# A change to a kernel

A Trainium2 kernel in raw Bass. Each change is traced through the code before it is run; then its result is given, and at the end why.

## The inputs

The reference program's inputs, by name, type and shape:

~~~text
x: float32 [6250, 128]
src: int32 [100000]
dst: int32 [100000]
edge_attr_128: float32 [100000, 128]
edge_attr_16: float32 [100000, 16]
edge_weight: float32 [100000]
L0_gnn_Wm1: float32 [306, 128]
L0_gnn_bm1: float32 [128]
L0_gnn_Wm2: float32 [128, 128]
L0_gnn_bm2: float32 [128]
L0_gnn_Wm3: float32 [128, 128]
L0_gnn_bm3: float32 [128]
L0_gnn_Wu1: float32 [256, 128]
L0_gnn_bu1: float32 [128]
L0_gnn_Wu2: float32 [128, 128]
L0_gnn_bu2: float32 [128]
L0_gnn_Wi1: float32 [128, 128]
L0_gnn_bi1: float32 [128]
L0_gnn_Wi2: float32 [128, 128]
L0_gnn_bi2: float32 [128]
L1_gnn_att_w: float32 [1, 384]
L1_gnn_att_b: float32 [1]
~~~

## The kernel

This version passes the check below. Parts that the changes do not touch are left out, as marked.

~~~python
import math
N, E, H = 6250, 100000, 128
P = 128
NB = 49
NP = NB * P
ME = 512
M = 196
LASTB = E - ME
DUP = M * ME - E
TR = 6400
K = 4
RAD = 50
GRP = 4
W = 78
TOP = NP - W
FULL = NB - 1
NE, NGP, NOD = 8, 6, 4
NRD, NVAL, NQW = 6, 3, 4
NWN, NO2, NPR = 4, 4, 2
NCT, NCO, NCP = 7, 6, 3
RC = H + 3
GROUPS = ((62, 6, 504, 408), (51, 5, 404, 324), (39, 4, 296, 232), (27, 3, 188, 148), (17, 2, 104, 80))
NG = len(GROUPS)
FIRST = [sum(q[0] for q in GROUPS[:i]) for i in range(NG)]
LAST = [sum(q[0] for q in GROUPS[:i + 1]) - 1 for i in range(NG)]
# ... lines 26 to 31 stand in the diff
    return next(i for i in range(NG) if m <= LAST[i])
def make_units():
    out = []
    for g, (_, k, _, _) in enumerate(GROUPS):
        nb = min(3, 6 // k)
        out += [(g, b, min(nb, NB - b), 0, k) for b in range(0, NB, nb)]
    return out
def make_nodes():
    done = [min(M, math.ceil(math.sqrt(2 * P * (j + 1) / N) * E / ME) + 2) for j in range(NPAIR - 2)] + [M, M]
# ... lines 41 to 45 left out
NDONE, NTICK = make_nodes()
# ... lines 47 to 58 left out
NQ, NM = P - W, N // (P - W)
NLK = 5
assert NQ * NM == N and NM <= P - 3
def limits():
    low = [2 * P * sum(1 for k in NDONE[:-2] if k <= m) for m in range(M)]
    high = [FREE - W if m < NFREE else 2 * EARLY * P - W if m < NEARLY else TOP for m in range(M)]
# ... lines 65 to 69 left out
def make_ticks():
    ticks = {}
    first = 0
    for g in range(NG):
        n = sum(1 for q in UNITS if q[0] == g) + (SKIP if g == 0 else 0)
        if g < NG - 1:
            a = max(LAST[g] + 7, RL + (BATCH[1][1] - BATCH[1][0] + 1) // 2 + 13)
            d = LAST[g + 1] + 7 - a
            for j in range(n):
                ticks.setdefault(a + j * d // n, []).append(first + j)
        else:
            ticks.setdefault(M + 5, []).extend(range(first, first + n + 2))
        first += n
# ... lines 83 to 87 left out
def make_fills():
    out = []
    for g, (_, k, mn, mnl) in enumerate(GROUPS):
        for r in range(mn, k * P, 28):
            out.append((g, 0, FULL, r, min(r + 28, k * P)))
        out.append((g, FULL, NB, mnl, k * P))
# ... lines 94 to 100 stand in the diff
    def __init__(self, e, met=(), base=()):
        self.e, self.met, self.base = e, dict(met), dict(base)
    def wait_ge(self, sem, value):
        if value > 0:
            value += self.base.get(sem.name, 0)
        if self.met.get(sem.name, 0) < value:
            self.e.wait_ge(sem, value)
            self.met[sem.name] = value
class Region:
    def __init__(self, t, size):
        self.t, self.size, self.off = t, size, 0
    def take(self, shape, dt, words):
        assert self.off + words <= self.size
        v = self.t[:, self.off:self.off + words]
        self.off += words
        if dt is not None:
            v = v.bitcast(dt)
        if len(shape) == 2:
            v = v.rearrange("p (a b) -> p a b", a=shape[0])
        if len(shape) == 3:
            v = v.rearrange("p (a b c) -> p a b c", a=shape[0], b=shape[1])
        return v
PRO = ("z0", "zx", "z1", "brow", "cst", "risrc", "ridst", "ld", "c0", "c1", "b3", "r0", "rt", "r1", "r2", "xt", "xtc",
       "r3", "bsr", "relrow", "rd", "rb", "rel", "flag", "c2", "wt", "c3", "wready", "pp", "pv", "qp", "qv", "tp", "tq",
       "acc0", "lim") + tuple(f"pt{i}" for i in range(6))
LAYER = (tuple(f"rb{i}" for i in range(3)) + tuple(f"qw{i}" for i in range(NQW)) + tuple(f"gp{i}" for i in range(NGP))
         + tuple(f"wb{i}" for i in range(4))
         + ("rsq", "rad", "oh", "od", "otd", "cnt", "h1p", "h1", "h2p", "h2", "w", "acch", "zacch", "rks", "rk", "rkm", "rkr",
# ... lines 129 to 138 left out
def gnn_kernel(nc, A, out):
# ... lines 140 to 142 left out
    f32, bf16, i32 = mybir.dt.float32, mybir.dt.bfloat16, mybir.dt.int32
    ALU, ACT, AX = mybir.AluOpType, mybir.ActivationFunctionType, mybir.AxisListType
    V, S, T, G, SP = nc.vector, nc.scalar, nc.tensor, nc.gpsimd, nc.sync
    COEFF = -0.5 / (10.0 / 49.0) ** 2
    ctx = ExitStack()
    with ctx:
# ... lines 149 to 154 left out
        def take(reg, shape, dt=f32):
            n = 1
            for k in shape:
                n *= k
            return reg.take(shape, None if dt == f32 else dt, n // 2 if dt == bf16 else n)
        s = {n: ctx.enter_context(nc.semaphore(n)) for n in PRO + LAYER + NODES + ROWS + REST}
        g = dict(zip(GENERAL, [s[n] for n in REST] + [s[n] for n in PRO if n in USED]))
        banks = [ctx.enter_context(nc.psum_tensor(f"bank{i}", [P, 512], f32)) for i in range(8)]
        rx, rt, ra = region("rx", 6400), region("rt", NP), region("ra", NB * (H + 2) + NP)
# ... lines 164 to 168 left out
        ident, iota = cst[:, 0:128], cst[:, 128:256]
        thr, wcol, dummy, noff, pcol, noffu, pcolk, onec = (cst[:, 256 + i:257 + i] for i in range(8))
# ... lines 171 to 174 left out
        lo = {k: sb("lo_" + k, [P, 4, M]) for k in "sd"}
        hi = {k: sb("hi_" + k, [P, 4, M]) for k in "sd"}
# ... lines 177 to 195 left out
        acc = sb("acc", [P, 3, NB])
# ... lines 197 to 202 left out
        ltb = sb("ltb", [P, P], bf16)
        okv = sb("okv", [P, 3 * NG + 3])
        okr = sb("okr", [1, 1], i32)
        ring = region("ring", 17408)
        zerof = rx.t[:, NB * H:(NB + 1) * H]
        ptab, qtab = dr("ptab", [NP, H]), dr("qtab", [NP, H])
        reld = dr("reld", [2 * P, ME], bf16)
        srcq = dr("srcq", [2 * P, ME], bf16)
        atab, btab = dr("atab", [NP]), dr("btab", [NP])
        bpar = dr("bpar", [NP, 3], bf16)
        gtab = [dr(f"gtab{i}", [NB * CAP[i] + (4 * P if i else RE * ME), RC]) for i in range(NG)]
        tabs = {k: [dr(f"tab_{k}{i}", [TR, H]) for i in range(K)] for k in ("s", "h", "d")}
        rows = take(ra, [2, 2, 512], i32)
        rlo, rhi = take(ra, [2, 512], i32), take(ra, [2, 512], i32)
# ... lines 217 to 220 left out
        ra.off = NB * (H + 2) + FREE
        brow, bres, bpart = take(ra, [3, H])[0:1], take(ra, [2, 3 * H])[0:1], take(ra, [3, 3 * H], bf16)[0:1]
        mn, mx, bs = take(ra, [2]), take(ra, [2]), take(ra, [2])
        bsr = take(ra, [2, P])
        ones1 = take(ra, [1])
        assert ra.off <= NB * (H + 2) + FREE + NGP * 4 * H
        ra.off = NB * (H + 2) + FREE + NGP * 4 * H
        relrow, qrow = [take(ra, [2, ME], bf16) for _ in range(2)]
        stp, stq = [[take(ring, [4, H]) for _ in range(13)] for _ in range(2)]
# ... lines 230 to 235 stand in the diff
        def doubled(t):
            return t[:, 0:DUP // P, M - 1], t[0:DUP % P, DUP // P:DUP // P + 1, M - 1]
        def prologue_sp(e):
            for j, nm in enumerate(("bm2", "bu1", "bi2")):
# ... lines 240 to 242 left out
            for _, name, u in SETS:
                for e0, n, p0, j in ((0, P, 0, 0), (P * ME, 67, 0, 1), (LASTB, 1, 67, 1)):
                    SP.dma_start(rows[p0:p0 + n, u, j, :], A[name][e0:e0 + n * ME].rearrange(
                        "(m e) -> m e", e=ME)).then_inc(s["ri" + name], 16)
# ... lines 247 to 256 left out
            SP.dma_start(attw[:, :, :].rearrange("p a f -> p (a f)"),
                         A["L1_gnn_att_w"].to_broadcast([P, 3 * H])).then_inc(s["ld"], 16)
            SP.dma_start(attb[:, :], A["L1_gnn_att_b"].rearrange("(o f) -> o f", o=1).to_broadcast(
# ... lines 260 to 264 left out
            for k in range(3):
                SP.dma_start(bias3[k:k + 1, :, :].rearrange("o a f -> o (a f)"), bpart[0:1, k, :]).then_inc(s["b3"], 16)
# ... lines 267 to 271 left out
            e.wait_ge(s["relrow"], 2)
            for n, m0 in SPANS:
                SP.dma_start(reld[m0:m0 + n, :], relrow[0:n, m0 // P, :]).then_inc(s["rd"], 16)
# ... lines 275 to 279 left out
            e.wait_ge(s["relrow"], 3)
            for n, m0 in SPANS:
                SP.dma_start(srcq[m0:m0 + n, :], qrow[0:n, m0 // P, :]).then_inc(s["rd"], 16)
# ... lines 283 to 287 left out
        def prologue_act(e):
# ... lines 289 to 296 left out
            for t in range(14):
                q = t
                if q < 13:
                    nq = min(4, NB - 4 * q)
                    e.wait_ge(s["xt"], q + 1)
                    S.copy(xT[:, 4 * q * P:(4 * q + nq) * P], banks[5 + q % 2][:, 0:nq * P]).then_inc(s["xtc"], 1)
# ... lines 303 to 313 left out
        def prologue_dve(e):
# ... lines 315 to 323 left out
            V.tensor_copy(iotab[:, :], iota).then_inc(s["c0"], 1)
# ... lines 325 to 334 left out
            for k, name, u in SETS:
                e.wait_ge(s["ri" + name], RI)
                e.wait_ge(s["r0"], 4 * u)
                V.tensor_single_scalar(rlo, rows[:, u], 127, ALU.bitwise_and).then_inc(s["r0"], 1)
                V.tensor_single_scalar(rhi, rows[:, u], 7, ALU.logical_shift_right).then_inc(s["r0"], 1)
                e.wait_ge(s["r0"], 4 * u + 2)
                e.wait_ge(s["rt"], 4 * u)
                V.tensor_copy(rlf, rlo).then_inc(s["r0"], 1)
                V.tensor_copy(rhf, rhi).then_inc(s["r0"], 1)
                for n, m0 in SPANS:
                    for dstc in (lo[k], hi[k]):
                        e.wait_ge(s["rt"], nt + 1)
                        V.tensor_copy(dstc[:, :, m0:m0 + n], banks[1 + nt % 4][:, :].rearrange(
                            "p (s m) -> p s m", s=4)[:, :, 0:n]).then_inc(s["r1"], 1)
                        nt += 1
            e.wait_ge(s["r1"], 8)
            V.scalar_tensor_tensor(out=mds0, in0=hi["s"][:, :, :], scalar=128.0, in1=lo["s"][:, :, :],
                                   op0=ALU.mult, op1=ALU.add).then_inc(s["r2"], 1)
            V.scalar_tensor_tensor(out=rel[:, :, :], in0=hi["d"][:, :, :], scalar=128.0, in1=lo["d"][:, :, :],
                                   op0=ALU.mult, op1=ALU.add).then_inc(s["r2"], 1)
            e.wait_ge(s["r2"], 1)
            V.tensor_copy(gis[:, :, :], mds0).then_inc(s["r2"], 1)
            e.wait_ge(s["r2"], 3)
            for t in (lo["s"], hi["s"], lo["d"], hi["d"]):
                for v in doubled(t):
                    V.memset(v, -1.0).then_inc(s["r2"], 1)
            V.tensor_scalar(ltb[:, :], iota, pcol, None, ALU.is_gt).then_inc(s["r2"], 1)
            V.tensor_reduce(mn, rows[:, 1], AX.X, ALU.min).then_inc(s["r3"], 1)
            V.tensor_reduce(mx, rows[:, 1], AX.X, ALU.max).then_inc(s["r3"], 1)
            e.wait_ge(s["r3"], 2)
            V.tensor_scalar(bs, mn, float(TOP), None, ALU.min).then_inc(s["r3"], 1)
            e.wait_ge(s["r3"], 3)
            V.tensor_copy(bsr, bs.rearrange("p (a o) -> p a o", o=1).to_broadcast([P, 2, P])).then_inc(s["r3"], 1)
            for j in range(2):
                V.tensor_scalar(relrow[:, j, :], rows[:, 1, j, :], bs[:, j:j + 1], None, ALU.subtract).then_inc(s["relrow"], 1)
            V.tensor_tensor(mx, mx, bs, ALU.subtract).then_inc(s["r3"], 1)
            e.wait_ge(s["r3"], 5)
            V.tensor_scalar(mx, mx, float(W - 1), None, ALU.is_gt).then_inc(s["bsr"], 1)
# ... lines 373 to 378 stand in the diff
            V.tensor_scalar(okv[0:1, 3 * NG:3 * NG + 1], banks[6][0:1, 256:257], 0.0, None, ALU.is_equal)
# ... lines 380 to 388 stand in the diff
            e.wait_ge(s["r0"], 10)
            V.tensor_copy(rlo, rlf).then_inc(s["r0"], 1)
            e.wait_ge(s["r0"], 11)
            V.tensor_single_scalar(rhi, rlo, 20, ALU.logical_shift_right).then_inc(s["r0"], 1)
            e.wait_ge(s["r0"], 12)
            V.tensor_copy(qrow, rhi).then_inc(s["relrow"], 1)
            e.wait_ge(s["b3"], 48)
# ... lines 396 to 398 left out
            V.tensor_copy(bm3r, bcol[:, 0:1].to_broadcast([P, H])).then_inc(s["c2"], 1)
# ... lines 400 to 406 left out
        def prologue_pe(e):
            nt = 0
            e.wait_ge(s["cst"], 16)
            for t in range(14):
                if t in (3, 6):
                    u = t // 6
                    e.wait_ge(s["r0"], 4 * u + 4)
                    for n, m0 in SPANS:
                        for srcr in (rlf, rhf):
                            e.wait_ge(s["r1"], nt - 3)
# ... lines 417 to 419 left out
                            i.then_inc(s["rt"], 1)
                            nt += 1
                q = t
                if q < 13:
                    e.wait_ge(s[f"pt{q // 3}"], 16)
                    e.wait_ge(s["zx"], 1)
                    e.wait_ge(s["xtc"], q - 1)
                    for j in range(min(4, NB - 4 * q)):
                        i = T.transpose(banks[5 + q % 2][:, j * P:(j + 1) * P], x_sb[:, 4 * q + j, :], ident)
                    i.then_inc(s["xt"], 1)
                q = t - 1
                if q >= 0:
                    e.wait_ge(s["pt5"], 16)
                    e.wait_ge(s["xtc"], q + 1)
# ... lines 434 to 439 left out
            e.wait_ge(s["bsr"], 1)
            e.wait_ge(s["z1"], 1)
            e.wait_ge(s["xtc"], 13)
            for j, (n, _) in enumerate(SPANS):
                T.matmul(banks[5][:, j * P:j * P + n], bsr[:, j, :], ident[:, 0:n], start=(j == 0), stop=True,
                         skip_group_check=True)
                T.matmul(banks[6][0:1, j * P:j * P + n], bs[:, j:j + 1], ident[:, 0:n], start=(j == 0), stop=True,
                         skip_group_check=True)
            for j in range(2):
                i = T.matmul(banks[6][0:1, 256:257], mx[:, j:j + 1], ones1, start=False, stop=(j == 1),
                             skip_group_check=True)
            i.then_inc(s["rb"], 1)
            e.wait_ge(s["r1"], 8)
# ... lines 453 to 471 left out
        def settled(e):
            e.wait_ge(s["r2"], 12)
# ... lines 474 to 480 left out
            e.wait_ge(s["b3"], 48)
            e.wait_ge(s["rd"], 64)
            e.wait_ge(s["xt"], 13)
# ... lines 484 to 562 left out
        iotap, attp = banks[0][:, 0:P], banks[0][:, P:2 * P]
        abp0, rlocp, rsump = banks[0][:, 2 * P:3 * P], banks[0][:, 2 * P:2 * P + NB], banks[0][:, 2 * P + 52:2 * P + 56]
        bwinp = banks[0][:, 3 * P:3 * P + W]
        rx.off = rt.off = ring.off = 0
        ra.off = NB * (H + 2) + FREE
        gp = [take(ra, [4, H]) for _ in range(NGP)]
        rad = [take(ra, [ME]) for _ in range(4)]
# ... lines 570 to 577 stand in the diff
        h1 = [take(ring, [ME]) for _ in range(2)]
        val = [take(ring, [4, H]) for _ in range(NVAL)]
        rtmp = take(ring, [4, NB])
        rtot = take(ring, [NB])
        gmm = take(ring, [3])
        drow, drow0 = take(ring, [4]), take(ring, [4])
        nu, nt_, nz, nr = [take(ring, [2, H]) for _ in range(4)]
        sqj, dotj = [[take(ring, [H]) for _ in range(2)] for _ in range(2)]
        ring.off -= 2 * H
        abq3 = take(ring, [H, 3], bf16)
        ring.off += 2 * H - 3 * H // 2
        abr = take(ring, [H])
        dearly = abr[:, 0:4 * RE].rearrange("p (s i) -> p s i", s=4)
        abq, abq0 = take(ring, [H]), take(ring, [H])
        rest0 = ring.off
        od2 = [take(ring, [4, W]) for _ in range(NO2)]
        prod = [take(ring, [4, H + W]) for _ in range(NPR)]
        bwin = [take(ring, [W]) for _ in range(NWN)]
# ... lines 596 to 601 stand in the diff
        def chunk(t, lag):
# ... lines 603 to 608 stand in the diff
            e.wait_ge(s["rp"], min(M, t - 1 - R0))
# ... lines 610 to 616 stand in the diff
                if NTICK[j] + k == t:
                    return j, PAIRS[j], len(PAIRS[j])
            return None, None, None
        def window(eng, m):
            return eng.value_load(baser[0:1, m:m + 1], min_val=0, max_val=TOP)
        def radial_load(e, q, wb, sem):
            for half in range(2):
                for c in range(2):
                    e0 = edge0(q * GRP + half * 2 + c)
                    SP.dma_start(wb[64 * half:64 * half + 64, c, :], A["edge_weight"][e0:e0 + ME].rearrange(
                        "(o e) -> o e", o=1).to_broadcast([64, ME])).then_inc(sem, 16)
# ... lines 628 to 630 left out
        def dist_load(e, i):
            e0 = edge0(i)
            SP.dma_start(rad[i % NRD][64:128, :], A["edge_weight"][e0:e0 + ME].rearrange("(o e) -> o e", o=1).to_broadcast(
                [64, ME])).then_inc(s[f"wb{i % 4}"], 16)
        def radial_exp(rd, wb):
            return S.activation(rd, wb, ACT.Exp, scale=COEFF)
# ... lines 637 to 648 left out
        def batch_act(e, t):
# ... lines 650 to 659 left out
            for b in blocks_of(u, k - 3):
                e.wait_ge(s["xn"], b + 1)
                e.wait_ge(s["sq"], b - 1)
                S.activation(sqj[b % 2], x_sb[:, b, :], ACT.Square, accum_out=nb[1][:, b:b + 1]).then_inc(s["sq"], 1)
# ... lines 664 to 667 left out
        def batch_dve(e, c, t):
# ... lines 669 to 679 left out
            for b in blocks_of(u, k - 3):
                e.wait_ge(s["xn"], b + 1)
                e.wait_ge(s["abw"], 48 * u)
                for j in range(2):
                    e.wait_ge(s["dots"], 2 * b + j - 1)
                    V.tensor_tensor_reduce(out=dotj[j], in0=x_sb[:, b, :], in1=attw[:, j, :], scale=1.0, scalar=0.0,
                                           op0=ALU.mult, op1=ALU.add, accum_out=ab[j][:, b:b + 1]).then_inc(s["dots"], 1)
# ... lines 687 to 739 left out
        def window_load(e, i):
            e.wait_ge(s["abw"], 48)
            e.wait_ge(s["dm"], i - NWN + 1)
            SP.dma_start(bwin[i % NWN], btab[bass.ds(window(SP, i), W)].rearrange("(o w) -> o w", o=1).to_broadcast(
                [P, W])).then_inc(s[f"wn{i % NWN}"], 16)
# ... lines 745 to 769 left out
        def rows_act(e, i):
            if 0 <= i < M:
# ... lines 772 to 774 left out
                if i < C1:
                    for n in range(4):
                        k = S.activation(prod[i % NPR][:, n, :], prod[i % NPR][:, n, :], ACT.Identity,
                                         accum_out=row[i % NE][:, n, H:H + 1])
# ... lines 779 to 788 left out
        def rows_read(e, r):
            i = r - 2 if r - 2 < RL - 1 else r - 3
            if 0 <= i < M and not (i == RL - 2 and r == RL + 1):
# ... lines 792 to 799 left out
                V.tensor_tensor(v, v, row_bank(i)[:, 256:256 + W], ALU.add).then_inc(s["acce"], 1)
        def rows_dve(e, r):
            i = r
            if 0 <= i < M:
# ... lines 804 to 806 left out
                V.tensor_tensor(od2[i % NO2], iotap[:, 0:W].rearrange("p (o b) -> p o b", o=1).to_broadcast([P, 4, W]),
                                rel[:, :, i:i + 1].to_broadcast([P, 4, W]), ALU.is_equal).then_inc(s["odr"], 1)
# ... lines 809 to 840 left out
        def layer_sp(e):
            settled(e)
            for k in range(NQW):
                SP.dma_start(qw[k][W:P, :], A["L0_gnn_Wm1"][256:256 + RAD, :]).then_inc(s[f"qw{k}"], 16)
            for t in TICKS:
                for i in duo_at(t, 1):
                    e.wait_ge(s["h1p"], i - NRD + 1)
# ... lines 848 to 850 left out
                if i is not None:
                    e.wait_ge(s["otd"], i - 2)
                    SP.dma_start(rb[i % 3][0:W].rearrange("p s e -> p (s e)"), reld[i:i + 1, :].to_broadcast([W, ME])).then_inc(
                        s[f"rb{i % 3}"], 16)
                i = chunk(t, 0)
                if i is not None:
                    e.wait_ge(s["h1p"], i - NQW + 1)
                    SP.dma_start(qw[i % NQW][0:W], qtab[bass.ds(window(SP, i), W), :]).then_inc(s[f"qw{i % NQW}"], 16)
                if 8 <= t < 8 + 2 * len(FILLS) and t % 2 == 0:
                    q, b0, b1, r0, r1 = FILLS[(t - 8) // 2]
                    e.wait_ge(s["pat"], 1)
                    SP.dma_start(
                        gtab[q][0:NB * CAP[q], :].rearrange("(b r) f -> b (r f)", r=CAP[q])[b0:b1, r0 * RC:r1 * RC].rearrange(
                            "b (r f) -> b r f", f=FILL * RC),
                        pat[0:b1 - b0, :].rearrange("p (o f) -> p o f", o=1).to_broadcast(
                            [b1 - b0, (r1 - r0) // FILL, FILL * RC])).then_inc(s["zf"], 16)
                if t == M + 4:
                    e.wait_ge(s["h1p"], M)
                    for b0, b1 in ZBLOCKS:
                        SP.dma_start(acce[:, b0 * P:b1 * P].rearrange("p (b f) -> p b f", f=H), zerof[:, 0:H].rearrange(
                            "p (o f) -> p o f", o=1).to_broadcast([P, b1 - b0, H])).then_inc(s["zacc"], 16)
                batch_sp(e, t)
                rows_sp(e, t - R0)
        def layer_pool(e):
            e.wait_ge(s["tp"], 13 * 16)
            e.wait_ge(s["r2"], 3)
            e.wait_ge(s["b3"], 48)
            e.wait_ge(s["rb"], 1)
            e.wait_ge(s["c1"], 5)
            e.wait_ge(s["r3"], 5)
# ... lines 881 to 890 left out
        def layer_act(e):
            settled(e)
            S.copy(acch.rearrange("p (b f) -> p b f", f=H), zerof.rearrange("p (o f) -> p o f", o=1).to_broadcast([P, NB, H]))
            S.copy(acce[:, 0:FREE].rearrange("p (b f) -> p b f", f=H), zerof.rearrange(
                "p (o f) -> p o f", o=1).to_broadcast([P, FREE // P, H])).then_inc(s["zacch"], 1)
            for t in TICKS:
                i = chunk(t, 5)
                if i is not None:
                    e.wait_ge(s["h2p"], i + 1)
                    e.wait_ge(s["w"], i - NVAL + 1)
                    S.activation(val[i % NVAL].rearrange("p s f -> p (s f)"), banks[(2, 6)[i % 2]][:, :], ACT.Silu).then_inc(
                        s["h2"], 1)
                for i in duo_at(t, 0):
                    v = rad[i % NRD][64:128, :]
                    e.wait_ge(s[f"wb{i % 4}"], 16 * (i // 4 + 1))
                    S.activation(v, v, ACT.Square, bias=noffu[64:128]).then_inc(s["rsq"], 1)
                for i in duo_at(t, -1):
                    v = rad[i % NRD][64:128, :]
                    e.wait_ge(s["rsq"], i + 1)
                    radial_exp(v, v).then_inc(s["rad"], 1)
                i = chunk(t, 3)
                if i is not None:
# ... lines 913 to 916 left out
                if j is not None:
# ... lines 918 to 922 left out
                if j is not None:
                    e.wait_ge(s["nz"], j + 1)
                    e.wait_ge(s["n1"], j)
                    S.activation(nu[:, 0:n, :], nz[:, 0:n, :], ACT.Silu).then_inc(s["nu"], 1)
                batch_act(e, t)
                rows_act(e, t - R0)
# ... lines 929 to 934 stand in the diff
            V.memset(pat, 0.0).then_inc(s["self"], 1)
            for r in row:
                V.memset(r[:, :, H + 1:H + 2], 1.0)
            for n in range(4):
                V.tensor_scalar(drow[:, n:n + 1], pcol, float(n * P + NB * CAP[NG - 1]), None, ALU.add)
                V.tensor_scalar(drow0[:, n:n + 1], pcol, float(n * P + NB * CAP[0]), None, ALU.add)
            V.memset(rtot, 0.0)
            for v in ohs:
# ... lines 943 to 945 left out
            V.scalar_tensor_tensor(out=dearly, in0=iota[:, 0:RE].rearrange("p (o i) -> p o i", o=1).to_broadcast([P, 4, RE]),
                                   scalar=float(ME), in1=drow0.rearrange("p (s o) -> p s o", o=1).to_broadcast([P, 4, RE]),
                                   op0=ALU.mult, op1=ALU.add).then_inc(s["idxe"], 1)
            V.memset(pos0[:, 0, :], 0.0).then_inc(s["rks"], 1)
            for n in range(1, 4):
                V.tensor_tensor(pos0[:, n, :], hi["s"][:, 0, :], hi["s"][:, n, :], ALU.is_equal).then_inc(s["rks"], 1)
            for j, (n, u) in enumerate(((2, 1), (3, 1), (3, 2))):
                v = rtmp.rearrange("p s b -> p (s b)")
                e.wait_ge(s["rks"], 4 + 2 * j)
                V.tensor_tensor(v, hi["s"][:, u, :], hi["s"][:, n, :], ALU.is_equal).then_inc(s["rks"], 1)
# ... lines 956 to 958 left out
            for q in range(NG):
                v = pos0[:, :, FIRST[q]:LAST[q] + 1]
                V.scalar_tensor_tensor(out=v, in0=hi["s"][:, :, FIRST[q]:LAST[q] + 1], scalar=float(CAP[q]), in1=v, op0=ALU.mult,
                                       op1=ALU.add).then_inc(s["rks"], 1)
            e.wait_ge(s["rks"], 10 + NG)
            for v, d in zip(doubled(pos0), (drow[:, 0:DUP // P], drow[0:DUP % P, DUP // P:DUP // P + 1])):
# ... lines 965 to 971 left out
            for t in TICKS:
                rows_read(e, t - R0)
                i = chunk(t, 8)
                if i is not None:
                    e.wait_ge(s["zacch"], 1)
                    e.wait_ge(s["acch"], i)
                    small_done(e, t)
                    v = acch[:, bass.ds(window(V, i), W)]
                    V.tensor_tensor(v, v, small_bank(t - 1)[:, 0:W], ALU.add).then_inc(s["acch"], 1)
                i = chunk(t, 2)
                if i is not None:
                    small_done(e, t)
                    e.wait_ge(s["tot"], i)
# ... lines 985 to 1006 stand in the diff
                i = chunk(t, 5)
                if i is not None:
                    e.wait_ge(s["w"], i - NOD + 1)
                    V.tensor_tensor(ohd[i % NOD], iotap[:, 0:W].rearrange("p (o b) -> p o b", o=1).to_broadcast([P, 4, W]),
                                    rel[:, :, i:i + 1].to_broadcast([P, 4, W]), ALU.is_equal).then_inc(s["od"], 1)
                i = chunk(t, 2)
                if i is not None:
                    q = group_of(i)
                    e.wait_ge(s["rkt"], i + 1)
                    V.tensor_tensor(rtmp, rlocp.rearrange("p (o b) -> p o b", o=1).to_broadcast([P, 4, NB]),
                                    ohs[i % 3][:, :, 0:NB], ALU.mult).then_inc(s["rkm"], 1)
# ... lines 1018 to 1044 left out
                        e.wait_ge(s["totd"], NG)
                        V.tensor_reduce(okv[0:1, 0:1], okv[0:1, 0:3 * NG + 3], AX.X, ALU.min).then_inc(s["self"], 1)
                        e.wait_ge(s["self"], 2 + NG)
                        V.tensor_copy(okr[:, :], okv[0:1, 0:1]).then_inc(s["ok"], 1)
                i = chunk(t, 2)
# ... lines 1050 to 1057 stand in the diff
                    e.wait_ge(s["n3"], j + 1)
                    V.tensor_tensor(xv, xv, banks[4][:, 0:n * P].rearrange("p (u f) -> p u f", u=n), ALU.add).then_inc(
                        s["nx"], 1)
                    e.wait_ge(s["nx"], j + 1)
                    for u, b in enumerate(bl):
# ... lines 1063 to 1065 left out
                j, bl, n = pair_at(t, 2)
                if j is not None:
                    e.wait_ge(s["n1"], j + 1)
                    e.wait_ge(s["n2"], j)
                    V.tensor_copy(nt_[:, 0:n, :], banks[4][:, 0:n * P].rearrange("p (u f) -> p u f", u=n)).then_inc(
# ... lines 1071 to 1077 stand in the diff
                        k = V.scalar_tensor_tensor(out=nz[:, u, :], in0=vbc[:, :], scalar=acc[:, 1, b:b + 1],
                                                   in1=banks[4][:, u * P:(u + 1) * P], op0=ALU.mult, op1=ALU.add)
                    k.then_inc(s["nz"], 1)
                batch_dve(e, c, t)
                rows_dve(e, t - R0)
        def layer_pe(e):
# ... lines 1084 to 1109 stand in the diff
                    first = False
                rows_pe(e, t - R0, first)
                i = chunk(t, 5)
                if i is not None:
                    bk = banks[(2, 6)[i % 2]]
                    e.wait_ge(s["h2"], i - 1)
                    T.matmul(bk[:, :], onesb[:, :], bm2r[:, :, :].rearrange("p s f -> p (s f)"), start=True, stop=False,
                             skip_group_check=True)
                    e.wait_ge(s["h1"], i + 1)
                    for n in range(4):
                        k = T.matmul(bk[:, n * P:(n + 1) * P], h1[i % 2][:, n * P:(n + 1) * P], wm2[:, :], start=False, stop=True,
                                     skip_group_check=True)
                    k.then_inc(s["h2p"], 1)
                i = chunk(t, 3)
                if i is not None:
# ... lines 1125 to 1127 left out
                    for n in range(4):
                        T.matmul(bk[:, n * P:(n + 1) * P], v[:, n, :], ident, start=(n == 0), stop=False, is_transpose=True,
                                 skip_group_check=True)
                    e.wait_ge(s["otd"], i + 1)
                    e.wait_ge(s[f"qw{i % NQW}"], 16 * (i // NQW + 2))
                    T.matmul(bk[:, :], qw[i % NQW], rad[i % NRD], start=False, stop=True, skip_group_check=True).then_inc(
                        s["h1p"], 1)
                j, bl, n = pair_at(t, 4)
                if j is not None:
# ... lines 1137 to 1139 left out
                    for u in range(n):
                        T.matmul(bk[:, u * P:(u + 1) * P], onesb[:, :], bias3[:, 2, :], start=(u == 0), stop=False,
                                 skip_group_check=True)
                        k = T.matmul(bk[:, u * P:(u + 1) * P], nr[:, u, :], wi2[:, :], start=False, stop=True,
                                     skip_group_check=True)
                    k.then_inc(s["n3"], 1)
                j, bl, n = pair_at(t, 3)
                if j is not None:
                    tables_read(e, t)
                    e.wait_ge(s["nt"], j + 1)
                    T.matmul(banks[4][:, 0:n * P], w21[:, :], nt_[:, 0:n, :], start=True, stop=True,
                             skip_group_check=True).then_inc(s["n2"], 1)
# ... lines 1152 to 1159 left out
                if j is not None:
                    e.wait_ge(s["acch"], NDONE[j])
                    e.wait_ge(s["nx"], j)
                    tables_read(e, t)
                    for u, b in enumerate(bl):
                        T.matmul(banks[4][:, u * P:(u + 1) * P], xT[:, b * P:(b + 1) * P], wu1[:, 0, :], start=(u == 0), stop=False,
                                 skip_group_check=True)
                        T.matmul(banks[4][:, u * P:(u + 1) * P], onesb[:, :], bias3[:, 1, :], start=False, stop=False,
                                 skip_group_check=True)
                        k = T.matmul(banks[4][:, u * P:(u + 1) * P], acch[:, b * P:(b + 1) * P], w31[:, :], start=False, stop=True,
                                     skip_group_check=True)
                    k.then_inc(s["n0"], 1)
                batch_pe(e, t)
        ring.off = 0
# ... lines 1174 to 1181 left out
        rt.off = 0
# ... lines 1183 to 1189 left out
        rt.off = 0
# ... lines 1191 to 1204 left out
        def rest_sp(e):
            def unit_load(u):
# ... lines 1207 to 1213 left out
                if u < N0:
                    SP.dma_start(arow[u % NCT], atab[b0 * P:(b0 + 1) * P].rearrange("(o f) -> o f", o=1).to_broadcast([P, P])).then_inc(
# ... lines 1216 to 1252 left out
        def rest_act(e):
# ... lines 1254 to 1269 left out
            e.wait_ge(s["cnt"], M + 2)
# ... lines 1271 to 1277 left out
            for h, (c0, c1) in enumerate(PARTS):
                for b in range(c0, c1):
                    e.wait_ge(s["f1"], b // 3 + 1)
                    e.wait_ge(s["sq"], NB + b - 1)
                    S.activation(sqj[b % 2], sup[:, b, :], ACT.Square, accum_out=nb[1][:, b:b + 1]).then_inc(s["sq"], 1)
# ... lines 1283 to 1290 left out
        def rest_dve(e):
            c = Chain(e, s["chain"], 1 + CHLOG + CHTAB)
            e.wait_ge(s["n0"], NPAIR)
            V.tensor_scalar(rcnt[:, 1, :], acc[:, 1, :], 1.0, None, ALU.max).then_inc(s["cnt"], 1)
            e.wait_ge(s["cnt"], M + 1)
            V.reciprocal(rcnt[:, 1, :], rcnt[:, 1, :]).then_inc(s["cnt"], 1)
# ... lines 1297 to 1307 left out
            for r in RTICKS:
# ... lines 1309 to 1320 left out
                if C1 <= i < M:
                    look_loaded(e, i)
                    V.tensor_scalar(lkr[i % NLK], lkr[i % NLK], pcolk, None, ALU.is_equal).then_inc(lk["oht"], 1)
                rows_dve(e, r)
                for k in UTICK.get(r, []):
                    u = unit_at(k)
                    if u is not None:
# ... lines 1328 to 1331 left out
                        V.tensor_tensor(o[:, 0:nt, :], iotap.rearrange("p (o b) -> p o b", o=1).to_broadcast([P, nt, P]),
                                        v[:, 0:nt, RC - 1:RC].to_broadcast([P, nt, P]), ALU.is_equal).then_inc(s["coh"], 1)
# ... lines 1334 to 1448 left out
        rx.off = rt.off = ra.off = ring.off = 0
# ... lines 1450 to 1697 left out
        def general_pe(e):
# ... lines 1699 to 1712 left out
            def scatter(j, have, count):
# ... lines 1714 to 1724 left out
                for n in range(4):
                    T.matmul(banks[5][:, n * P:(n + 1) * P], gsel[:, n, :], gval[:, n, :], start=(n == 0), stop=True,
                             skip_group_check=True)
# ... lines 1728 to 1730 left out
            for m in range(M):
# ... lines 1732 to 1735 left out
                for n in range(4):
                    T.matmul(banks[1][:, n * P:(n + 1) * P], ggp[:, n, :], ident, start=False, stop=False, skip_group_check=True)
                    i = T.matmul(banks[1][:, n * P:(n + 1) * P], ggq[:, n, :], ident, start=False, stop=True,
                                 skip_group_check=True)
                i.then_inc(g["h1p"], 1)
                e.wait_ge(g["h2"], m)
                T.matmul(banks[2][:, :], onesb[:, :], bm2r[:, :, :].rearrange("p s f -> p (s f)"), start=True, stop=False,
                         skip_group_check=True)
                e.wait_ge(g["h1"], m + 1)
                for n in range(4):
                    i = T.matmul(banks[2][:, n * P:(n + 1) * P], gh1[:, n * P:(n + 1) * P], wm2[:, :], start=False, stop=True,
                                 skip_group_check=True)
# ... lines 1748 to 1750 left out
            for j in range(M, NS):
                u = (j - M) % 2
                hot(j)
                for n in range(4):
                    i = T.matmul(banks[0][:, u * NB:(u + 1) * NB], gohl[:, n, :], gohh[:, n, 0:NB], start=False, stop=False,
                                 skip_group_check=True)
# ... lines 1757 to 1779 left out
            for m in range(M):
# ... lines 1781 to 1790 left out
                for n in range(4):
                    i = T.matmul(banks[0][:, 98:147], gohlf[:, n, :], goha[:, n, :], start=False, stop=False,
                                 skip_group_check=True)
# ... lines 1794 to 1829 left out
def consts():
# ... lines 1831 to 1838 left out
    off = np.linspace(0.0, 10.0, 50).astype(np.float32)
# ... lines 1840 to 1863 left out
~~~

## The check

Each version is built for the chip and then run in the instruction-level simulator with its race detector on. The run must end, and the outputs must be finite and agree with the reference within bounds. A version can fail by a data race, a semaphore race, a deadlock, NaN or inf, wrong values, a read of memory that it has not written, or a refusal by the build. The simulator fills memory that was never written with NaN and refuses most reads of bytes that still belong to an earlier tile.

## Change 1, to the kernel above

~~~diff
--- before.py
+++ after.py
@@ -26,6 +26,7 @@
 CAP = [q[1] * P for q in GROUPS]
 FILL = 4
 NCST = 264
+WN0 = 17408 - 2 * M
 def edge0(m):
     return min(m * ME, LASTB)
 def group_of(m):
@@ -94,7 +95,7 @@
     return out
 FILLS = make_fills()
 USED = {"z0": 2, "zx": 1, "z1": 1, "brow": 48, "cst": 16, "risrc": 48, "ridst": 48, "ld": 224, "c0": 1, "c1": 5,
-        "b3": 48, "r0": 12, "rt": 8, "r1": 8, "r2": 12, "xt": 13, "xtc": 13, "r3": 8, "bsr": 1, "relrow": 3, "rd": 64, "rb": 1,
+        "b3": 48, "r0": 12, "rt": 8, "r1": 8, "r2": 12, "xt": 13, "xtc": 13, "r3": 14, "bsr": 1, "relrow": 3, "rd": 64, "rb": 1,
         "rel": 2, "flag": 1, "c2": 5, "wt": 2, "c3": 1, "wready": 1, "pp": 13, "pv": 13, "qp": 13, "qv": 13, "tp": 208, "tq": 208,
         "acc0": 2, "lim": 16}
 class Eng:
@@ -230,6 +231,9 @@
         mds0 = take(ring, [4, M])
         lims, limok = take(ring, [2, M])[0:1], take(ring, [2, M])[0:1]
         sp1 = take(ring, [1])
+        assert ring.off <= WN0
+        ring.off = WN0
+        wlo, whi = (take(ring, [M])[0:W] for _ in range(2))
         ring.off = 0
         SETS = (("s", "src", 0), ("d", "dst", 1))
         SPANS = ((P, 0), (M - P, P))
@@ -373,6 +377,7 @@
             e.wait_ge(s["rb"], 1)
             V.tensor_tensor(rel[:, :, :], rel[:, :, :], banks[5][:, 0:M].rearrange(
                 "p (o m) -> p o m", o=1).to_broadcast([P, 4, M]), ALU.subtract).then_inc(s["r3"], 1)
+            V.tensor_scalar(wlo, banks[5][0:W, 0:M], pcol[0:W], None, ALU.add).then_inc(s["r3"], 1)
             e.wait_ge(s["r3"], 6)
             for v in doubled(rel):
                 V.memset(v, -1.0).then_inc(s["rel"], 1)
@@ -380,9 +385,19 @@
             e.wait_ge(s["lim"], 16)
             for j, sign in enumerate((ALU.is_ge, ALU.is_le)):
                 V.tensor_tensor(limok[:, j, :], banks[6][0:1, 0:M], lims[:, j, :], sign).then_inc(s["r3"], 1)
-            e.wait_ge(s["r3"], 8)
+            e.wait_ge(s["r3"], 9)
             V.tensor_reduce(okv[0:1, 3 * NG + 1:3 * NG + 3], limok, AX.X, ALU.min)
             V.tensor_copy(baser[0:1, 0:M], banks[6][0:1, 0:M]).then_inc(s["flag"], 1)
+            node, part = whi.bitcast(i32), mds0[0:W, 0, :].bitcast(i32)
+            V.tensor_copy(node, wlo).then_inc(s["r3"], 1)
+            e.wait_ge(s["r3"], 10)
+            V.tensor_single_scalar(part, node, 127, ALU.bitwise_and).then_inc(s["r3"], 1)
+            e.wait_ge(s["r3"], 11)
+            V.tensor_copy(wlo, part).then_inc(s["r3"], 1)
+            e.wait_ge(s["r3"], 12)
+            V.tensor_single_scalar(part, node, 7, ALU.logical_shift_right).then_inc(s["r3"], 1)
+            e.wait_ge(s["r3"], 13)
+            V.tensor_copy(whi, part).then_inc(s["r3"], 1)
             V.tensor_copy(rhf, rows[:, 0]).then_inc(s["r0"], 1)
             e.wait_ge(s["r0"], 9)
             V.tensor_scalar(rlf, rhf, 8389.0, None, ALU.mult).then_inc(s["r0"], 1)
@@ -570,8 +585,9 @@
         ohd = [take(ring, [4, W]) for _ in range(NOD)]
         qw = [take(ring, [H]) for _ in range(NQW)]
         rad += [take(ring, [ME]) for _ in range(NRD - 4)]
-        ohl = [take(ring, [4, P], bf16) for _ in range(2)]
-        ohh = [take(ring, [4, NB + 1], bf16) for _ in range(2)]
+        cl = [take(ring, [P]) for _ in range(2)]
+        ch = [take(ring, [NB + 1]) for _ in range(2)]
+        cw = take(ring, [4])[0:W]
         ohs = [take(ring, [4, NB + 1], bf16) for _ in range(3)]
         hsum = [take(ring, [NB + 1], bf16) for _ in range(3)]
         rb = [take(ring, [4, P], bf16) for _ in range(3)]
@@ -596,6 +612,7 @@
         row = [take(ring, [4, RC]) for _ in range(NE)]
         pat = take(ring, [FILL * RC])
         lgs = [take(ring, [4]) for _ in range(2)]
+        assert ring.off <= WN0
         TICKS = range(-6, LASTT)
         ZBLOCKS = [(b, min(b + 7, NB)) for b in range(FREE // P, NB, 7)]
         ZACC = 16 * len(ZBLOCKS)
@@ -603,6 +620,10 @@
             return t - lag if 0 <= t - lag < M else None
         def small_bank(t):
             return banks[(3, 7)[t % 2]]
+        def src_masks(i):
+            return i + 1 + max(0, i - 2)
+        def dst_masks(i):
+            return i + 1 + min(M, i + 3)
         def small_done(e, t):
             e.wait_ge(s["w"], min(M, t - 7))
             e.wait_ge(s["rk"], min(M, t - 1))
@@ -610,7 +631,7 @@
         def small_free(e, t):
             e.wait_ge(s["acch"], min(M, t - 8))
             e.wait_ge(s["tot"], min(M, t - 2))
-            e.wait_ge(s["cnt"], min(M, t - 2))
+            e.wait_ge(s["cnt"], min(M, t - 5))
             e.wait_ge(s["acce"], min(M, t - R0 - 2))
         def pair_at(t, k):
             for j in range(NPAIR):
@@ -929,6 +950,7 @@
         def layer_dve(e):
             c = Chain(e, s["chain"])
             settled(e)
+            e.wait_ge(s["r3"], 14)
             V.tensor_copy(iotap, iota).then_inc(s["acc0"], 1)
             V.tensor_copy(attp, attw[:, 2, :]).then_inc(s["acc0"], 1)
             V.memset(acc[:, 1, :], 0.0)
@@ -985,22 +1007,27 @@
                     e.wait_ge(s["totd"], group_of(i))
                     V.tensor_tensor(rlocp, rtot, small_bank(t - 1)[:, 128:128 + NB], ALU.add).then_inc(s["rkt"], 1)
                     V.tensor_tensor(rtot, rtot, small_bank(t - 1)[:, 192:192 + NB], ALU.add).then_inc(s["tot"], 1)
+                i = chunk(t, 5)
+                if i is not None:
+                    small_done(e, t)
                     e.wait_ge(s["cnt"], i)
                     e.wait_ge(s["nz"], sum(1 for q in NTICK if q + 1 < t))
                     V.tensor_tensor(acc[:, 1, :], acc[:, 1, :], small_bank(t - 1)[:, 344:344 + NB], ALU.add).then_inc(s["cnt"], 1)
+                i = chunk(t, 3)
+                if i is not None:
+                    small_done(e, t)
+                    e.wait_ge(s["otd"], i + 1)
+                    V.tensor_scalar(cl[i % 2][0:W], iota[0:W], wlo[:, i:i + 1], None, ALU.is_equal)
+                    V.tensor_scalar(ch[i % 2][0:W, 0:NB], iota[0:W, 0:NB], whi[:, i:i + 1], cw[:, i % 4:i % 4 + 1], ALU.is_equal,
+                                    ALU.mult).then_inc(s["oh"], 1)
                 i = chunk(t, 0)
                 if i is not None:
-                    l, h, hs = ohl[i % 2], ohh[i % 2], ohs[i % 3]
-                    e.wait_ge(s["rk"], i - 1)
-                    V.tensor_tensor(l, iotap.rearrange("p (o b) -> p o b", o=1).to_broadcast([P, 4, P]),
-                                    lo["d"][:, :, i:i + 1].to_broadcast([P, 4, P]), ALU.is_equal)
-                    V.tensor_tensor(h[:, :, 0:NB], iotap[:, 0:NB].rearrange("p (o b) -> p o b", o=1).to_broadcast([P, 4, NB]),
-                                    hi["d"][:, :, i:i + 1].to_broadcast([P, 4, NB]), ALU.is_equal)
+                    hs = ohs[i % 3]
                     e.wait_ge(s["rkm"], i - 2)
                     V.tensor_tensor(hs[:, :, 0:NB], iotap[:, 0:NB].rearrange("p (o b) -> p o b", o=1).to_broadcast([P, 4, NB]),
                                     hi["s"][:, :, i:i + 1].to_broadcast([P, 4, NB]), ALU.is_equal).then_inc(s["oh"], 1)
                     e.wait_ge(s["rk"], i - 2)
-                    e.wait_ge(s["oh"], i + 1)
+                    e.wait_ge(s["oh"], src_masks(i))
                     with nc.allow_low_precision("counts up to four"):
                         V.tensor_reduce(hsum[i % 3][:, 0:NB], hs[:, :, 0:NB].rearrange("p s b -> p b s"), AX.X, ALU.add).then_inc(
                             s["rks"], 1)
@@ -1050,8 +1077,12 @@
                 if i is not None:
                     e.wait_ge(s["rad"], i + 1)
                     e.wait_ge(s[f"rb{i % 3}"], 16 * (i // 3 + 1))
-                    V.tensor_scalar(rad[i % NRD][0:W, :], rb[i % 3][0:W].rearrange("p s e -> p (s e)"), pcol[0:W], None,
-                                    ALU.is_equal).then_inc(s["otd"], 1)
+                    o, v = rad[i % NRD][0:W, :], rb[i % 3][0:W].rearrange("p s e -> p (s e)")
+                    d = DUP if i == M - 1 else 0
+                    if d:
+                        V.tensor_scalar(o[:, 0:d], v[:, 0:d], pcol[0:W], None, ALU.is_equal)
+                    V.tensor_scalar(o[:, d:ME], v[:, d:ME], pcol[0:W], 0.0, ALU.is_equal, ALU.add,
+                                    accum_out=cw[:, i % 4:i % 4 + 1]).then_inc(s["otd"], 1)
                 j, bl, n = pair_at(t, 4)
                 if j is not None:
                     xv = x_sb[:, bl[0]:bl[0] + n, :]
@@ -1071,7 +1102,7 @@
                         s["nt"], 1)
                 j, bl, n = pair_at(t, 1)
                 if j is not None:
-                    e.wait_ge(s["cnt"], NDONE[j])
+                    e.wait_ge(s["cnt"], max(NDONE[j], min(M, t - 4)))
                     e.wait_ge(s["n0"], j + 1)
                     e.wait_ge(s["nu"], j)
                     for u, b in enumerate(bl):
@@ -1084,26 +1115,28 @@
             settled(e)
             for t in TICKS:
                 first = True
+                i = chunk(t, 4)
+                if i is not None:
+                    small_free(e, t)
+                    e.wait_ge(s["oh"], dst_masks(i))
+                    T.matmul(small_bank(t)[:, 344:344 + NB], cl[i % 2][0:W], ch[i % 2][0:W, 0:NB], start=True, stop=True,
+                             skip_group_check=True)
+                    first = False
                 i = chunk(t, 7)
                 if i is not None:
                     small_free(e, t)
                     e.wait_ge(s["od"], i + 1)
                     e.wait_ge(s["h2"], i + 1)
                     for n in range(4):
-                        k = T.matmul(small_bank(t)[:, 0:W], val[i % NVAL][:, n, :], ohd[i % NOD][:, n, :], start=(n == 0),
+                        k = T.matmul(small_bank(t)[:, 0:W], val[i % NVAL][:, n, :], ohd[i % NOD][:, n, :], start=(first and n == 0),
                                      stop=(n == 3), skip_group_check=True)
                     k.then_inc(s["w"], 1)
                     first = False
                 i = chunk(t, 1)
                 if i is not None:
                     small_free(e, t)
-                    l, h = ohl[i % 2], ohh[i % 2]
-                    e.wait_ge(s["oh"], i + 1)
-                    for n in range(4):
-                        T.matmul(small_bank(t)[:, 344:344 + NB], l[:, n, :], h[:, n, 0:NB], start=(first and n == 0), stop=(n == 3),
-                                 skip_group_check=True)
                     e.wait_ge(s["rks"], 12 + NG + i + 1)
-                    T.matmul(small_bank(t)[:, 128:128 + NB], ltb[:, :], hsum[i % 3][:, 0:NB], start=False, stop=True,
+                    T.matmul(small_bank(t)[:, 128:128 + NB], ltb[:, :], hsum[i % 3][:, 0:NB], start=first, stop=True,
                              skip_group_check=True)
                     T.matmul(small_bank(t)[:, 192:192 + NB], onesb[:, :], hsum[i % 3][:, 0:NB], start=False, stop=True,
                              skip_group_check=True).then_inc(s["rk"], 1)
~~~

### Trace

1. Hunks in order.
   - Constant `WN0 = 17408 - 392 = 17016`.
   - `USED["r3"]` goes from 8 to 14.
   - Prologue ring: `wlo`, `whi`, each [78, 196], at words 17016 to 17408.
   - Prologue DVE: `wlo` is formed from `banks[5]`; the `r3` wait goes from 8 to 9; five ops split window nodes into low and high parts through `mds0`.
   - Layer ring: `ohl`/`ohh` are replaced by `cl`, `ch`, `cw`; an assert against `WN0` is added.
   - `src_masks`/`dst_masks` give values for `oh`; `small_free` waits for `cnt` at t-5.
   - `layer_dve`: `r3` 14 wait; the count add moves to lag 5; destination masks at lag 3; `otd` op gains `accum_out=cw`; the `nz` wait on `cnt` changes.
   - `layer_pe`: one fp32 count matmul at lag 4, first in the tick; the four bf16 ones go; start flags change.

2. Layer ring space, in words: `ohd` 1248, `qw` 512, `rad` 1024, `cl` 256, `ch` 100, `cw` 4, `ohs` 300, `hsum` 75, `rb` 768 give 4287. `h1` 1024, `val` 3x512 = 1536, `rtmp` 196, `rtot` 49, `gmm` 3, two `drow` 8 give 7103. `nu..nr` 1024, `sqj`/`dotj` 512 (the `abq3` overlay nets zero), `abr` 128, `abq`/`abq0` 256 give 9023. `od2` 1248, `prod` 1648, `bwin` 312, `row` 4192, `pat` 524, `lgs` 8 give 16955. This is 61 words (244 bytes) below 17016, so the assert holds. Prologue: 26x512 + 784 + 784 + 1 = 14881, also below. `rest0` drops by 352 words to 9023; the rest-phase allocations below it are left out.

3. Count of `r3`: mn, mx, bs, bsr, mx = 5; rel = 6; wlo = 7; limok = 8, 9; node = 10; part = 11; wlo = 12; part = 13; whi = 14. The wait for 6 before `doubled(rel)` still covers rel. The wait for 9 covers both limok ops and wlo. `USED` 14 is exact.

4. Is the in-place split safe? `node` and `whi` share bytes. `node` is written (10), read by the AND (11) and the shift (13); `whi` is overwritten only after the wait for 13. `part` is rewritten after the wait for 12, once `wlo` has read it. `mds0`'s printed reader is the `gis` copy, and `r2` 3 was waited for. The int32 ops match the `rlo` pattern. Node ids reach at most 6194 + 77 = 6271, exact in fp32. `banks[5]` column m holds base m on all partitions through `bsr` times `ident`, so `wlo` starts as base + w. Bank 5 is read after `rb` 1. Later prologue PE writes to bank 5, if any, and the body of `settled` are left out. `layer_dve` waits for 14 before any mask read.

5. Can `oh` name the wrong increment? In DVE tick t the lag-3 increment comes before the lag-0 one. Tick 0: source 0 gives 1; `src_masks(0)` = 1. Tick 3: destination 0 makes 4, and `dst_masks(0)` = 1+3 = 4; source 3 makes 5, and `src_masks(3)` = 4+1 = 5. Tick 100: destination 97 gives 98+100 = 198, and the formula gives 198. Last: destination 195 at tick 198 gives 196+196 = 392, and the formula agrees. PE asks for `dst_masks(i)` at tick i+4, after DVE tick i+3. No cycle forms there.

6. `cw`: `otd` for i runs at tick i+2 and writes `cw[:, i % 4]`. The masks run at tick i+3 after `otd` >= i+1, which supplies the completion wait that a DVE read after write needs. Slot reuse is at tick i+6, after the read, which the `oh` wait at `src_masks` in tick i+3 covers. Last chunk: DUP = 352, so the first 352 columns go to an op without accumulator and 160 are counted. `doubled` masks the same edges, 2x128 + 96. The one-hot in `rad` is still written over all 512 columns. op1 add makes the accumulator a sum. Both pointer scalars of `ch` are fp32, so they share one dtype, as the Trainium skill's Vector engine page asks.

7. Is `cl[i % 2]` overwritten under PE? Masks i+2 run at DVE tick i+5 after `small_done`, which waits for `rk` >= i+4. That increment is on PE tick i+4, behind the count matmul for i. The TensorE page gives matmuls in-order completion. At the tail, i = 193, tick 198: `rk` is capped at 196, reached in tick 196, but `w` >= 191 is reached in PE tick 197, again behind count matmul 193. This closes the reuse of `cl` and `ch`.

8. Count add at lag 5: for i = 0, tick 5 reads `small_bank(4)`, where PE tick 4 wrote; `rk` >= 4 covers it. For i = 195, tick 200 reads bank of tick 199; `w` >= 193 is tick 199's increment. Row writes in the same bank are held by the `rp` wait in `small_done`. Before PE tick t rewrites the bank of t-2, the count reader is DVE tick t-1, index t-6, value t-5: exactly the new `cnt` wait. The bank conflict is closed.

9. Start flags: the count matmul is first with `start=True`, writing 128 output partitions, then `first` is false. Val (0:78), rank (128:177, 192:241), rows (256:334) and counts (344:393) use disjoint columns. The `has_written` rule on the PSUM page lets later groups overwrite with start false. When lag 4 is absent, `first` passes on to lag 7, lag 1 or the row matmuls. The matmul operands are both fp32, [78,128] and [78,49], from partition 0.

10. Removed waits: `rk` >= i-1 at lag 0 guarded only `ohl`/`ohh`. `ohs` keeps `rkm` i-2, `hsum` keeps `rk` i-2. PE lag 1 lost `oh`, but `rks` follows the reduce that itself waited for `oh`.

11. Are counts late for the node step? The `nz` op waits for `cnt` at max(NDONE, min(196, t-4)). DVE tick t has already issued index t-5, value t-4. PE's `n0` needs `acch` >= NDONE, which lags at 8, so the counts of lag 5 are ahead; no deadlock. The t-4 term covers the newest write to `acc`. The last pairs wait for 196, so `rest_dve` reads finished counts.

12. The new matmul computes, per node, the sum over window slots of count times low mask times high mask, the same in-degree as before. No fault follows from the printed lines. The riskiest access is the reuse of `cl`/`ch` and the bank at the tail, closed for `cl`/`ch` by `e.wait_ge(s["w"], min(M, t - 7))` together with `rk`, and for the bank by the new `cnt` wait as well. What remains is the left-out bank 5 use and the rest-phase layout. The forecast is a pass.

Verdict before the run: it passes the check (chance of passing: 83 in 100).

### Result

The version passed the check. It also gave the right result on a Trainium2 chip.

## Why change 1 passed

A near version failed with a data race:

~~~text
RaceCondition: Single-core race (core 0)
READ(acc) without proper synchronization with prior op WRITE(acc) which is DVE instruction #3072, but this READ is only synchronized with DVE instructions through #3068.
Prior Instruction I-52086 : DVE TensorTensor wait:S[cnt]>=195 out=[dt.float32@acc_set+49:[[147, 128], [1, 49]]] in=[dt.float32@acc_set+49:[[147, 128], [1, 49]], dt.float32@bank7_set+344:[[512, 128], [1, 49]]] op=AluOpType.add  update:S[cnt]++1
[cut]
~~~

From that version to this one:

~~~diff
--- before.py
+++ after.py
@@ -1103,5 +1103,5 @@
                 j, bl, n = pair_at(t, 1)
                 if j is not None:
-                    e.wait_ge(s["cnt"], NDONE[j])
+                    e.wait_ge(s["cnt"], max(NDONE[j], min(M, t - 4)))
                     e.wait_ge(s["n0"], j + 1)
                     e.wait_ge(s["nu"], j)
~~~

The delicate place is the node update, which reads `acc[:, 1, b:b + 1]` as a per-partition scalar soon after the count add writes `acc[:, 1, :]` on the same engine. At tick t the newest add is chunk t-5, which brings `cnt` to t-4. The line that keeps it right is `e.wait_ge(s["cnt"], max(NDONE[j], min(M, t - 4)))`.

The near version waited only for `NDONE[j]`. Its message names the prior op: an add into `acc` waiting for `cnt` at 195 and reading `bank7`, so chunk 195 at tick 200, since `small_bank(199)` is bank 7. The message is cut before the reader; it is likely this node op, for a pair whose `NDONE[j]` is below 196. Columns of the nodes it uses may already be final, but the add rewrites all 49.

The rule comes from the Vector engine page and the message: issue order does not make a same-engine read after write safe. A completion wait is needed.

In the earlier passing kernel the add ran at lag 2. Up to tick 195, `e.wait_ge(s["oh"], i + 1)` waited on an op issued after it; for the last ticks, rank waits in left-out lines likely did so. At tick 200 neither the lag-0, lag-2 nor lag-3 blocks run.

The trace in hindsight. Step 11 decided it: it set the newest add's value t-4 against the new wait and noted that this "covers the newest write to `acc`". Step 12 then named the reuse of `cl`/`ch` and the bank as riskiest, though the near version failed on `acc`. Recounted: 16955 words against 17016, `r3` 14, `oh` 198 at tick 100 and 392 at the end, and the bank wait t-5. Steps 2, 4 and 12 left the rest-phase layout, other uses of bank 5 and `settled` open on left-out lines; the simulator pass shows no fault there in simulation, and the chip gave the right result.

To carry over. When an accumulating write moves to a later lag, check every same-engine reader of that tile at the tail ticks, where neighbouring blocks and their waits have ended, and require a wait for the newest write issued, not only for the count the data needs.
